# A change to a kernel

A Trainium2 kernel in raw Bass. Each change is traced through the code before it is run; then its result is given, and at the end why.

## The inputs

From the reference program:

~~~python
kernel_name = 'mk_decoder_postln_d1_seqx_r8_446aa3'
~~~

The reference program's inputs, by name, type and shape:

~~~text
x: float32 [8, 256, 128]
ctx_1024: float32 [8, 512, 128]
mask_BxS2_bk0: bool [8, 512]
L0_attn_q_proj_weight: float32 [128, 128]
L0_attn_k_proj_weight: float32 [128, 128]
L0_attn_v_proj_weight: float32 [128, 128]
L0_attn_o_proj_weight: float32 [128, 128]
L0_xattn_g1: float32 [128]
L0_xattn_b1: float32 [128]
L0_xattn_g2: float32 [128]
L0_xattn_b2: float32 [128]
L0_xattn_Wq: float32 [128, 1024]
L0_xattn_Wkv: float32 [128, 2048]
L0_xattn_Wout: float32 [1024, 128]
L0_ffn_w_router: float32 [128, 8]
L0_ffn_w1: float32 [8, 128, 256]
L0_ffn_w3: float32 [8, 128, 256]
L0_ffn_w2: float32 [8, 256, 128]
L0_ffn_sw1: float32 [128, 256]
L0_ffn_sw3: float32 [128, 256]
L0_ffn_sw2: float32 [256, 128]
~~~

## The kernel

This version passes the check below. Parts that the changes do not touch are left out, as marked.

~~~python
from contextlib import ExitStack
from functools import partial
import concourse.bass as bass
from concourse import mybir
ALU = mybir.AluOpType
ACT = mybir.ActivationFunctionType
AX = mybir.AxisListType
F32 = mybir.dt.float32
F32R = mybir.dt.float32r
U8 = mybir.dt.uint8
U32 = mybir.dt.uint32
P = 128
BANK = 512
SLOTS = 3
O_BANK = 2 * SLOTS
BIG = 1e30
EPS = 1e-5
class Shared:
    pass
class Order:
    def __init__(self, batches, units, starts):
        self.batches = batches
        due = []
        for kind, (count, first) in starts.items():
            for i in range(count):
                at = first + i * units / count
                due.append((at % units, kind, int(-(at // units)), i))
        due.sort(key=lambda d: d[0])
        self.steps = [d[1:] for d in due]
        assert all(-1 <= rel <= 1 for _, rel, _ in self.steps)
    def window(self, w):
        return [s for s in self.steps if 0 <= w + s[1] < self.batches]
    def run(self, engine, emit, unroll):
        def one(w, value):
            for kind, rel, i in self.window(w):
                emit(kind, value + rel, (w + rel) % 2, i)
        one(-1, -1)
        one(0, 0)
        with engine.Fori(0, (self.batches - 2) // unroll) as turn:
            for n in range(unroll):
                one(1 + n, turn * unroll + 1 + n)
        one(self.batches - 1, self.batches - 1)
        one(self.batches, self.batches)
class Turns:
    def __init__(self, order, kinds, places):
        self.batches, self.places = order.batches, places
        self.mine = [s for s in order.steps if s[0] in kinds]
        assert len(self.mine) % places == 0
        self.at = {(kind, i): n for n, (kind, _, i) in enumerate(self.mine)}
    def place(self, kind, i):
        return self.at[kind, i] % self.places
    def before(self, kind, batch, i):
        while True:
            n = self.at[kind, i]
            rel = self.mine[n][1]
            kind, rel2, i = self.mine[n - self.places]
            batch = batch + (rel2 - rel - (n < self.places))
            if not isinstance(batch, int) or 0 <= batch < self.batches:
                return kind, batch, i
            if batch < -2:
                return None
def hold(dve, place):
    dve.memset(place, 0.0)
def wait(engine, semaphore, count):
    if not isinstance(count, int) or count > 0:
        engine.wait_ge(semaphore, count)
def decoder_layer(nc, x, ctx, mask, wq, wk, wv, wo, g1, b1, g2, b2, xwq, xwkv, xwout,
                  w_router, w1, w3, w2, sw1, sw3, sw2, out):
    B, S, D = x.shape
    C = ctx.shape[1]
    T = S // P
    CT = C // P
    KT = CT + T
    KEYS = C + S
    SH = 16
    SD = D // SH
    SG = 4
    XH = 16
    XD = xwq.shape[1] // XH
    PAIRS = XH // 2
    INNER = XH * XD
    E, _, HID = w1.shape
    HB = HID // P
    NE = E + 1
    assert D == P and XD == 64 and SD == 8 and S == 2 * P and HB == 2
    top = ExitStack()
    def sem(name):
        return top.enter_context(nc.semaphore(name))
    def sb(stack, name, shape, dt=F32):
        return stack.enter_context(nc.sbuf_tensor(name, shape, dt))
    with top:
        ps = top.enter_context(nc.psum_tensor("ps", [P, 8, BANK], F32))
        def slot(s, n=2 * BANK, at=0):
            return ps[:, 2 * s:2 * s + 2, :].rearrange("p a b -> p (a b)")[:, at:at + n]
# ... lines 95 to 121 left out
        m.sw1, m.sw3, m.sw2, m.B, m.S, m.D = sw1, sw3, sw2, B, S, D
        m.T, m.C, m.CT, m.KT, m.KEYS, m.SH = T, C, CT, KT, KEYS, SH
        m.SD, m.SG, m.XH, m.XD, m.PAIRS, m.INNER = SD, SG, XH, XD, PAIRS, INNER
# ... lines 125 to 145 left out
    def per_tile(a, everything):
        v = a[:, :].rearrange("p (b k) -> p b k", k=KT)
        return v if everything else v[:, :, CT:KT]
# ... lines 149 to 153 left out
            def link(instruction):
                count[0] += 1
                instruction.then_inc(chain, 1)
                dve.wait_ge(chain, count[0])
            def moments(everything):
                st = rows if everything else rows[:, :, CT:KT, :]
                me, ve, mo, vo = (st[:, :, :, i] for i in (1, 2, 4, 5))
                m, v, t = (per_tile(a, everything) for a in (mean, var, tmp))
                link(dve.tensor_tensor(t, me, mo, ALU.subtract))
                link(dve.tensor_tensor(t, t, t, ALU.mult))
                link(dve.tensor_tensor(v, ve, vo, ALU.add))
                link(dve.tensor_scalar(v, v, 1.0 / P, EPS, ALU.mult, ALU.add))
                link(dve.tensor_scalar(t, t, 0.25, None, ALU.mult))
                link(dve.tensor_tensor(m, me, mo, ALU.add))
                link(dve.tensor_scalar(m, m, 0.5, None, ALU.mult))
                dve.tensor_tensor(v, v, t, ALU.add).then_inc(var_ready, 1)
            def reciprocal_root(n, everything):
                v, t, r = (per_tile(a, everything) for a in (var, tmp, rstd))
                dve.wait_ge(std_ready, n)
                link(dve.reciprocal(r, r))
                link(dve.tensor_tensor(t, r, r, ALU.mult))
                link(dve.tensor_tensor(t, t, v, ALU.mult))
                link(dve.tensor_scalar(t, t, -0.5, 1.5, ALU.mult, ALU.add))
                link(dve.tensor_tensor(r, r, t, ALU.mult))
            def at(i):
                return (i // T) * KT + CT + i % T
# ... lines 180 to 201 left out
        def _(act):
            for n, everything in enumerate(rounds):
                act.wait_ge(var_ready, n + 1)
                nc.scalar.activation(per_tile(rstd, everything), per_tile(var, everything),
                                     ACT.Sqrt).then_inc(std_ready, 1)
                if n == 0:
                    act.wait_ge(bias_ready, 1)
                    for i in range(1, tiles, 2):
                        at = (i // T) * KT + CT + i % T
                        nc.scalar.activation(state[:, i, :], state[:, i, :], ACT.Identity, scale=rstd[:, at:at + 1],
                                             bias=tmp[:, at:at + 1]).then_inc(act_tiles, 1)
        if out is not None:
            @block.sync
            def _(sp):
                rows_out = out.rearrange("b (j p) d -> p (b j) d", p=P)
                step = 2 * T
                for i in range(0, tiles, step):
                    sp.wait_ge(chain, 12 + (i + step) // 2)
                    sp.wait_ge(act_tiles, (i + step) // 2)
                    sp.dma_start(rows_out[:, i:i + step, :], state[:, i:i + step, :]).then_inc(stored, 16)
                sp.wait_ge(stored, 16 * (tiles // step))
def self_attention(nc, sem, sb, ps, m):
    B, S, D, T, C, CT, KT = m.B, m.S, m.D, m.T, m.C, m.CT, m.KT
    SH, SD, SG, INNER = m.SH, m.SD, m.SG, m.INNER
    ident, state, stats, gb = m.ident, m.state, m.stats, m.gb
    ctx_all, keep_all, wout, w_rt = m.ctx_all, m.keep_all, m.wout, m.w_rt
    SCALE = float(SD) ** -0.5
    HG = SH // SG
    PV_COLS = 3 * P
    RING = 8
    MASKED = 4
    BANKS = 6
    def bank(s, n=BANK, at=0):
        return ps[:, s, at:at + n]
# ... lines 236 to 274 left out
    cross_lo = sem("a_cross_lo")
    full = {k: sem(f"a_{k}_full") for k in ("T", "K", "Q", "V", "S", "PT", "R", "OUT")}
    xh_done, x_ready = sem("a_xh_done"), sem("a_x_ready")
    kh_done, k_ready = sem("a_kh_done"), sem("a_k_ready")
# ... lines 279 to 291 left out
    def taken(kind, batch, i):
        if kind == "PT":
            return (pt_dve if i % 2 else pt_act), batch * (SH // 2) + i // 2 + 1
        semaphore, per, steps = {
            "T": (x_ready, 1, 1), "K": (k_ready, SG, 1), "Q": (q_ready, SG, 1), "V": (v_ready, T, 1),
            "S": (masked_ready, SH * T, T), "R": (rsum_t_ready, SG, 1), "OUT": (added, 1, 1)}[kind]
        return semaphore, batch * per + (i + 1) * steps
    pe_order = Order(B, SH, {
        "S": (SH, -0.5), "PT": (SH, 4.75), "K": (SG, -3.5), "Q": (SG, -4), "V": (T, -4),
        "T": (1, -5), "R": (SG, 9.75), "PV": (SG, 9.5), "OUT": (1, 24)})
    dve_order = Order(B, SH, {
        "S": (SH, -0.5), "K": (SG, -3.5), "Q": (SG, -4.25), "PT": (SH // 2, 5.5),
        "XLO": (1, -5.25), "RECIP": (SG, 5.75), "NORM": (SG, 10), "OUT": (1, 23.5),
        "STATS": (1, 28), "V": (T, -4.5)})
    act_order = Order(B, SH, {
        "EXP": (SH, 3), "PT": (SH // 2, 6.75), "K": (SG, -1.75), "Q": (SG, -3), "R": (SG, 11.25),
        "T": (1, -3.5)})
    pool_order = Order(B, SH, {
        "Q_HEAD": (SH, 1.25), "WIDE": (SG, 10.75)})
    banks = Turns(pe_order, full, BANKS)
    x_rows = m.x.rearrange("b (j p) d -> b p j d", p=P)
    with nc.Block() as block:
# ... lines 314 to 317 left out
            def load(kind, b, par, i):
                wait(sp, added, b - 1)
                wait(sp, loaded_x, 16 * b)
                sp.dma_start(x_in[:, par, :, :], x_rows[b]).then_inc(loaded_x, 16)
# ... lines 322 to 330 left out
        def _(pool):
# ... lines 332 to 345 left out
            def emit(kind, b, par, i):
                if kind == "Q_HEAD":
# ... lines 348 to 350 left out
                    pool.tensor_tensor(q_head[:, i % 4, :], q_parts[:, g % 2, :].bitcast(F32),
                                       head_of[:, i % HG:i % HG + 1].broadcast_to([P, S]),
                                       ALU.mult).then_inc(q_head_ready, 1)
                if kind == "WIDE":
                    n = b * SG + i
                    wait(pool, full["R"], n - 1)
# ... lines 357 to 363 left out
        def _(act):
# ... lines 365 to 377 left out
            def emit(kind, b, par, i):
# ... lines 379 to 381 left out
                if kind in ("K", "Q"):
# ... lines 383 to 385 left out
                    nc.scalar.activation(round_kq[:, "KQ".index(kind), :], bank(banks.place(kind, i), S),
                                         ACT.Copy).then_inc(done, 1)
                if kind == "EXP":
                    n, g = b * SH + i, i // HG
                    wait(act, full["PT"], n - 3)
                    if i % HG == 0:
                        wait(act, rsum_ready, b * SG + g - 1)
                    for j, (lo, hi) in enumerate(((0, P), (P, PV_COLS))):
                        act.wait_ge(masked_ready, T * n + j + 1)
                        r = i % MASKED
                        nc.scalar.activation(probs[:, i % 4, lo:hi], masked[:, r, lo:hi], ACT.Exp,
                                             scale=-1.0, bias=low[:, r, j:j + 1],
                                             accum_out=sums[:, g % 2, j, i % HG:i % HG + 1]).then_inc(exp_done, 1)
                if kind == "PT":
                    g, h = 2 * i // HG, 2 * i
                    act.wait_ge(full["PT"], b * SH + h + 1)
                    wait(act, pv_done, b * SG + g - 1)
                    nc.scalar.activation(probs_t[:, h % RING, :], bank(banks.place("PT", h), PV_COLS),
                                         ACT.Copy).then_inc(pt_act, 1)
                if kind == "R":
# ... lines 406 to 410 left out
        def _(dve):
            count = [0]
            def link(instruction):
                count[0] += 1
                instruction.then_inc(setup, 1)
                dve.wait_ge(setup, count[0])
# ... lines 417 to 439 left out
            dve.wait_ge(loaded_b, 16)
            def emit(kind, b, par, i):
                if kind == "V":
                    dve.wait_ge(full["V"], b * T + i + 1)
                    wait(dve, pv_done, (b - 1) * SG + 1)
                    dve.tensor_copy(vals[:, par, i, :, 0:SD],
                                    bank(banks.place("V", i), D).rearrange("p (h c) -> p h c", h=SH)).then_inc(v_ready, 1)
                if kind == "XLO":
                    dve.wait_ge(xh_done, b + 1)
                    dve.tensor_tensor(xt_lo[:, par, :], bank(banks.place("T", 0), S),
                                      xt_hi[:, par, :].bitcast(F32), ALU.subtract).then_inc(x_ready, 1)
                if kind == "K":
                    dve.wait_ge(kh_done, b * SG + i + 1)
                    wait(dve, full["S"], (b - 1) * SH + HG * (i + 1))
                    dve.scalar_tensor_tensor(out=k_parts[:, i, :], in0=round_kq[:, 0, :].bitcast(F32),
                                             scalar=part[:, 0:1], in1=bank(banks.place("K", i), S),
                                             op0=ALU.mult, op1=ALU.add).then_inc(k_ready, 1)
                if kind == "Q":
                    dve.wait_ge(qh_done, b * SG + i + 1)
                    wait(dve, q_head_ready, b * SH + HG * (i - 1))
                    dve.scalar_tensor_tensor(out=q_parts[:, i % 2, :], in0=round_kq[:, 1, :].bitcast(F32),
                                             scalar=part[:, 1:2], in1=bank(banks.place("Q", i), S),
                                             op0=ALU.mult, op1=ALU.add).then_inc(q_ready, 1)
                if kind == "S":
                    n, s, r = b * SH + i, banks.place("S", i), i % MASKED
                    dve.wait_ge(consts, 5)
                    dve.wait_ge(full["S"], n + 1)
                    wait(dve, exp_done, T * (n + 1 - MASKED))
                    hold(dve, spare[:, r:r + 1])
                    for j, (lo, hi) in enumerate(((0, P), (P, PV_COLS))):
                        dve.tensor_tensor_reduce(masked[:, r, lo:hi], bank(s, hi - lo, j * S),
                                                 causal[:, S - (hi - lo):S], 1.0, 3e38, ALU.add, ALU.min,
                                                 low[:, r, j:j + 1]).then_inc(masked_ready, 1)
                if kind == "PT":
                    g, h = 2 * i // HG, 2 * i + 1
                    dve.wait_ge(full["PT"], b * SH + h + 1)
                    wait(dve, pv_done, b * SG + g - 1)
                    dve.tensor_copy(probs_t[:, h % RING, :], bank(banks.place("PT", h), PV_COLS)).then_inc(pt_dve, 1)
                if kind == "RECIP":
                    n = b * SG + i
                    dve.wait_ge(exp_done, T * HG * (n + 1))
                    wait(dve, wide_ready, n - 1)
                    dve.reciprocal(rsum[:, i % 2, :, :], sums[:, i % 2, :, :]).then_inc(rsum_ready, 1)
                if kind == "NORM":
                    n = b * SG + i
                    dve.wait_ge(rsum_t_ready, n + 1)
                    dve.wait_ge(pv_done, n + 1)
                    if i == 0:
                        wait(dve, full["OUT"], b)
                    dve.tensor_tensor(heads_t[:, i, :], ps[:, O_BANK + i % 2, 0:S], rsum_t[:, i % 2, :],
                                      ALU.mult).then_inc(heads_ready, 1)
                if kind == "OUT":
                    dve.wait_ge(full["OUT"], b + 1)
                    dve.tensor_tensor(state[:, bass.ds(b * T, T), :],
                                      bank(banks.place("OUT", 0), T * D).rearrange("p (t d) -> p t d", t=T),
                                      x_in[:, par, :, :], ALU.add).then_inc(added, 1)
                if kind == "STATS":
                    for j in range(CT):
                        dve.bn_stats(stats[:, bass.ds(b * KT + j, 1), :], ctx_all[:, bass.ds(b * CT + j, 1), :])
                    dve.wait_ge(added, b + 1)
                    for j in range(T):
                        last = dve.bn_stats(stats[:, bass.ds(b * KT + CT + j, 1), :], state[:, bass.ds(b * T + j, 1), :])
                    last.then_inc(measured, 1)
            dve_order.run(dve, emit, 2)
        @block.tensor
        def _(pe):
            pe.wait_ge(consts, 4)
            pe.wait_ge(loaded_w, 64)
            for i in range(3):
                last = nc.tensor.transpose(bank(0, P, i * P), raw[:, i, :], ident[:, :])
            last.then_inc(wt_full, 1)
            pe.wait_ge(setup, 4)
            for g in range(SG):
                last = nc.tensor.transpose(bank(2, P, g * P),
                                           wo_pad[:, 4 * g:4 * g + 4, :].rearrange("p h c -> p (h c)"), ident[:, :])
            last.then_inc(wt_full, 1)
            def emit(kind, b, par, i):
                if kind in full:
                    s = banks.place(kind, i)
                    earlier = banks.before(kind, b, i)
                    if earlier:
                        wait(pe, *taken(*earlier))
                if kind == "T":
                    pe.wait_ge(loaded_x, 16 * (b + 1))
                    for j in range(T):
                        last = nc.tensor.transpose(bank(s, P, j * P), x_in[:, par, j, :], ident[:, :])
                    last.then_inc(full["T"], 1)
                if kind in ("K", "Q", "V"):
                    pe.wait_ge(weights, 1)
                    pe.wait_ge(x_ready, b + 1)
                if kind in ("K", "Q"):
                    wh, wl = (a[:, i, :, :].rearrange("p r c -> p (r c)")
                              for a in ((ak_hi, ak_lo) if kind == "K" else (aq_hi, aq_lo)))
                    nc.tensor.matmul(bank(s, S), wh, xt_hi[:, par, :], start=True, stop=False)
                    nc.tensor.matmul(bank(s, S), wh, xt_lo[:, par, :], start=False, stop=False)
                    nc.tensor.matmul(bank(s, S), wl, xt_hi[:, par, :], start=False, stop=True).then_inc(full[kind], 1)
                if kind == "V":
                    wh, wl = wt_hi[:, 2, :], wt_lo[:, 2, :]
                    xh, xl = (a[:, par, i * P:(i + 1) * P] for a in (xt_hi, xt_lo))
                    nc.tensor.matmul(bank(s, D), xh, wh, start=True, stop=False)
                    nc.tensor.matmul(bank(s, D), xh, wl, start=False, stop=False)
                    nc.tensor.matmul(bank(s, D), xl, wh, start=False, stop=True).then_inc(full["V"], 1)
                if kind == "S":
                    pe.wait_ge(k_ready, b * SG + i // HG + 1)
                    pe.wait_ge(q_head_ready, b * SH + i + 1)
                    for j in range(T):
                        last = nc.tensor.matmul(bank(s, S, j * S), q_head[:, i % 4, j * P:(j + 1) * P],
                                                k_parts[:, i // HG, :], start=True, stop=True)
                    last.then_inc(full["S"], 1)
                if kind == "PT":
                    pe.wait_ge(exp_done, T * (b * SH + i + 1))
                    for j in range(3):
                        last = nc.tensor.transpose(bank(s, P, j * P), probs[:, i % 4, j * P:(j + 1) * P], ident[:, :])
                    last.then_inc(full["PT"], 1)
                if kind == "PV":
                    n = b * SG + i
                    pe.wait_ge(pt_act, (n + 1) * HG // 2)
                    pe.wait_ge(pt_dve, (n + 1) * HG // 2)
                    pe.wait_ge(v_ready, T * (b + 1))
                    wait(pe, heads_ready, n - 1)
                    for kt, lo in ((0, 0), (1, P)):
                        for j in range(HG):
                            h = i * HG + j
                            last = nc.tensor.matmul(ps[32 * j:32 * j + 32, O_BANK + i % 2, lo:S],
                                                    vals[:, par, kt, h, :],
                                                    probs_t[:, h % RING, kt * S:kt * S + S - lo],
                                                    start=(kt == 0), stop=(kt == 1), skip_group_check=True)
                    last.then_inc(pv_done, 1)
                if kind == "R":
                    pe.wait_ge(wide_ready, b * SG + i + 1)
                    for j in range(T):
                        last = nc.tensor.transpose(bank(s, P, j * P),
                                                   rsum_wide[:, i % 2, j, :, :].rearrange("p h c -> p (h c)"), ident[:, :])
                    last.then_inc(full["R"], 1)
                if kind == "OUT":
                    pe.wait_ge(weights, 2)
                    pe.wait_ge(heads_ready, SG * (b + 1))
                    for j in range(T):
                        for g in range(SG):
                            last = nc.tensor.matmul(bank(s, D, j * D), heads_t[:, g, j * P:(j + 1) * P], wo_t[:, g, :],
                                                    start=(g == 0), stop=(g == SG - 1))
                    last.then_inc(full["OUT"], 1)
            pe_order.run(pe, emit, 2)
    mem.close()
def cross_attention(nc, sem, sb, ps, slot, m):
    B, S, D, T, C, CT, KT, KEYS = m.B, m.S, m.D, m.T, m.C, m.CT, m.KT, m.KEYS
    XH, XD, PAIRS = m.XH, m.XD, m.PAIRS
    ident, state, stats, mean, rstd, gb = m.ident, m.state, m.stats, m.mean, m.rstd, m.gb
    UNITS = XH * T
    Q_SCALE = -float(XD) ** -0.5
    mem = ExitStack()
    bar = sb(mem, "bar", [P, 2, KEYS])
    normed = sb(mem, "normed", [P, KT, D])
    y = sb(mem, "y", [P, KEYS])
    k_raw = sb(mem, "k_raw", [P, KEYS])
    y_hi = sb(mem, "y_hi", [P, 2, KEYS], F32R)
    y_lo = sb(mem, "y_lo", [P, 2, KEYS], F32R)
    vals = sb(mem, "xvals", [P, 2, KT, 4 * XD])
    k_parts = sb(mem, "xk_parts", [P, 2, 2, KEYS], F32R)
    q_parts = sb(mem, "xq_parts", [P, 2, 2, S], F32R)
    masked = sb(mem, "xmasked", [P, 4, KEYS])
    spare = sb(mem, "xspare", [P, 4])
    low = sb(mem, "xlow", [P, 4])
    probs = sb(mem, "xprobs", [P, 4, KEYS])
    sums = sb(mem, "xsums", [P, 4, 2, T])
    rsum = sb(mem, "xrsum", [P, 2, 2, T])
    rsum_wide = sb(mem, "xrsum_wide", [P, 2, T, 2, XD])
    rsum_t = sb(mem, "xrsum_t", [P, 2, S])
    probs_t = sb(mem, "xprobs_t", [P, 4, KT, T, P])
    heads_t = sb(mem, "xheads_t", [P, PAIRS, S])
    bar_zeroed = sem("x_bar_zeroed")
    bar_ready = sem("x_bar_ready")
    normed_ready = sem("x_normed_ready")
    full = {k: sem(f"x_{k}_full") for k in ("TC", "TX", "K", "Q", "V", "S0", "S1", "PT", "R", "OUT")}
    yc_ready, yx_ready = sem("x_yc_ready"), sem("x_yx_ready")
    yh_done, y_split = sem("x_yh_done"), sem("x_y_split")
    k_out = sem("x_k_out")
    kh_done, k_ready = sem("x_kh_done"), sem("x_k_ready")
    qh_done, q_ready = sem("x_qh_done"), sem("x_q_ready")
    v_ready = sem("x_v_ready")
    masked_ready = sem("x_masked_ready")
    exp_done = sem("x_exp_done")
    pt_act, pt_dve = sem("x_pt_act"), sem("x_pt_dve")
    rsum_ready = sem("x_rsum_ready")
    wide_ready = sem("x_wide_ready")
    rsum_t_ready = sem("x_rsum_t_ready")
    pv_done = sem("x_pv_done")
    heads_ready = sem("x_heads_ready")
    added = sem("x_added")
    measured = sem("x_measured")
    def taken(kind, batch, i):
        if kind == "PT":
            return (pt_dve if i % 2 else pt_act), batch * (UNITS // 2) + i // 2 + 1
        if kind in ("S0", "S1"):
            return masked_ready, batch * UNITS + 2 * i + "01".index(kind[1]) + 1
        semaphore, per = {
            "TC": (yc_ready, 1), "TX": (yx_ready, 1), "K": (k_out, PAIRS), "Q": (q_ready, PAIRS),
            "V": (v_ready, PAIRS), "R": (rsum_t_ready, PAIRS), "OUT": (added, 1)}[kind]
        return semaphore, batch * per + i + 1
    pe_order = Order(B, UNITS, {
        "S0": (UNITS // 2, -2.25), "S1": (UNITS // 2, -2.25), "K": (PAIRS, -5.75), "Q": (PAIRS, -7.25), "V": (PAIRS, -4),
        "R": (PAIRS, 5.25), "PV": (PAIRS, 5), "PT": (UNITS, 0.75), "OUT": (1, 37.75),
        "TC": (1, -23), "TX": (1, -26)})
    dve_order = Order(B, UNITS, {
        "S": (UNITS, -1.75), "Q": (PAIRS, -6), "HI": (PAIRS, -4.25), "RECIP": (PAIRS, 2.5),
        "NORM": (PAIRS, 9.25), "PT": (UNITS // 2, 2.25), "OUT": (1, 38.5), "NORMED": (1, -26.75),
        "BAR": (1, -26), "Y": (1, -19)})
    act_order = Order(B, UNITS, {
        "K": (PAIRS, -5), "Q": (PAIRS, -6.75), "V": (PAIRS, -3.25), "R": (PAIRS, 5.5),
        "PT": (UNITS // 2, 1.25), "EXP": (UNITS, -1), "TC": (1, -22.75), "TX": (1, -26)})
    pool_order = Order(B, UNITS, {
        "LO": (PAIRS, -17.5), "WIDE": (PAIRS, -9.25), "Y": (1, -25)})
    NARROW = ("Q", "R", "TX", "OUT")
    wide = Turns(pe_order, [k for k in full if k not in NARROW], SLOTS)
    narrow = Turns(pe_order, NARROW, 1)
    NARROW_BANK, HEADS_BANK = O_BANK, O_BANK + 1
    def narrow_bank(n, at=0):
        return ps[:, NARROW_BANK, at:at + n]
    with nc.Block() as block:
        @block.gpsimd
        def _(pool):
            turns = Turns(pool_order, ("LO", "Y", "WIDE"), 1)
            def finished(kind, batch, i):
                semaphore, per = {"LO": (k_ready, PAIRS), "Y": (y_split, 1), "WIDE": (wide_ready, PAIRS)}[kind]
                return semaphore, batch * per + i + 1
            def emit(kind, b, par, i):
                earlier = turns.before(kind, b, i)
                if earlier:
                    wait(pool, *finished(*earlier))
                if kind == "LO":
                    pool.wait_ge(kh_done, b * PAIRS + i + 1)
                    pool.tensor_tensor(k_parts[:, i % 2, 1, :], k_raw[:, :],
                                       k_parts[:, i % 2, 0, :].bitcast(F32), ALU.subtract).then_inc(k_ready, 1)
                if kind == "Y":
                    pool.wait_ge(yh_done, b + 1)
                    pool.tensor_tensor(y_lo[:, par, :], y[:, :], y_hi[:, par, :].bitcast(F32),
                                       ALU.subtract).then_inc(y_split, 1)
                if kind == "WIDE":
                    n = b * PAIRS + i
                    pool.wait_ge(rsum_ready, n + 1)
                    wait(pool, full["R"], n - 1)
                    for j in range(T):
                        last = pool.tensor_tensor(rsum_wide[:, i % 2, j, :, :],
                                                  m.ones[:, 0:P].rearrange("p (a c) -> p a c", c=XD),
                                                  rsum[:, i % 2, :, j:j + 1].broadcast_to([P, 2, XD]), ALU.mult)
                    last.then_inc(wide_ready, 1)
            pool_order.run(pool, emit, 2)
        @block.scalar
        def _(act):
            def emit(kind, b, par, i):
                if kind in ("TC", "TX"):
                    act.wait_ge(full[kind], b + 1)
                    wait(act, y_split, b)
                    lo, hi, g, ready = {"TC": (0, C, 0, yc_ready), "TX": (C, KEYS, 2, yx_ready)}[kind]
                    nc.scalar.activation(y[:, lo:hi], (narrow_bank(hi - lo) if kind == "TX" else slot(wide.place(kind, 0), hi - lo)), ACT.Identity,
                                         scale=gb[:, g:g + 1], bias=gb[:, g + 1:g + 2]).then_inc(ready, 1)
                if kind == "K":
                    act.wait_ge(full["K"], b * PAIRS + i + 1)
                    wait(act, k_ready, b * PAIRS + i)
                    nc.scalar.activation(k_raw[:, :], slot(wide.place("K", i), KEYS), ACT.Copy).then_inc(k_out, 1)
                if kind == "Q":
                    act.wait_ge(full["Q"], b * PAIRS + i + 1)
                    wait(act, full["S1"], b * XH + 2 * (i - 1))
                    nc.scalar.activation(q_parts[:, i % 2, 0, :], narrow_bank(S),
                                         ACT.Copy, scale=Q_SCALE).then_inc(qh_done, 1)
                if kind == "V":
                    act.wait_ge(full["V"], b * PAIRS + i + 1)
                    wait(act, pv_done, b * PAIRS + i // 2 * 2 - 2)
                    half = slice(i % 2 * (KT // 2), (i % 2 + 1) * (KT // 2))
                    nc.scalar.activation(vals[:, i // 2 % 2, half, :].rearrange("p k c -> p (k c)"),
                                         slot(wide.place("V", i), KT // 2 * 4 * XD), ACT.Copy).then_inc(v_ready, 1)
                if kind == "EXP":
                    pair, n = i // 4, b * UNITS + i
                    wait(act, full["PT"], n - 3)
                    if i % 4 == 0:
                        wait(act, rsum_ready, b * PAIRS + pair - 3)
                    act.wait_ge(masked_ready, n + 1)
                    nc.scalar.activation(probs[:, i % 4, :], masked[:, i % 4, :], ACT.Exp, scale=-1.0,
                                         bias=low[:, i % 4:i % 4 + 1],
                                         accum_out=sums[:, pair % 4, i % 2, i // 2 % 2:i // 2 % 2 + 1]).then_inc(exp_done, 1)
                if kind == "PT":
                    act.wait_ge(full["PT"], b * UNITS + 2 * i + 1)
                    wait(act, pv_done, b * PAIRS + i // 2 - 1)
                    nc.scalar.activation(probs_t[:, 2 * (i // 2 % 2), :, i % 2, :],
                                         slot(wide.place("PT", 2 * i), KEYS).rearrange("p (k t) -> p k t", k=KT),
                                         ACT.Copy).then_inc(pt_act, 1)
                if kind == "R":
                    act.wait_ge(full["R"], b * PAIRS + i + 1)
                    wait(act, heads_ready, b * PAIRS + i - 1)
                    nc.scalar.activation(rsum_t[:, i % 2, :], narrow_bank(S), ACT.Copy).then_inc(rsum_t_ready, 1)
            act_order.run(act, emit, 2)
        @block.vector
        def _(dve):
            dve.memset(bar[:, :, C:KEYS], 0.0).then_inc(bar_zeroed, 1)
            def emit(kind, b, par, i):
                if kind == "NORMED":
                    wait(dve, full["TX"], b)
                    wait(dve, full["TC"], b)
                    for j in range(KT):
                        src = (m.ctx_all[:, bass.ds(b * CT + j, 1), :] if j < CT
                               else state[:, bass.ds(b * T + j - CT, 1), :])
                        last = dve.tensor_scalar(normed[:, j:j + 1, :], src, mean[:, bass.ds(b * KT + j, 1)],
                                                 rstd[:, bass.ds(b * KT + j, 1)], ALU.subtract, ALU.mult)
                    last.then_inc(normed_ready, 1)
                if kind == "BAR":
                    wait(dve, masked_ready, (b - 1) * UNITS)
                    dve.tensor_scalar(bar[:, par:par + 1, 0:C], m.keep_all[:, bass.ds(b, 1), :].bitcast(U8), -BIG, BIG,
                                      ALU.mult, ALU.add).then_inc(bar_ready, 1)
                if kind == "Y":
                    dve.wait_ge(yc_ready, b + 1)
                    dve.wait_ge(yx_ready, b + 1)
                    dve.tensor_copy(y_hi[:, par, :], y[:, :]).then_inc(yh_done, 1)
                if kind == "HI":
                    dve.wait_ge(k_out, b * PAIRS + i + 1)
                    wait(dve, full["S1"], b * XH + 2 * (i - 1))
                    dve.tensor_copy(k_parts[:, i % 2, 0, :], k_raw[:, :]).then_inc(kh_done, 1)
                if kind == "Q":
                    dve.wait_ge(qh_done, b * PAIRS + i + 1)
                    dve.scalar_tensor_tensor(out=q_parts[:, i % 2, 1, :], in0=narrow_bank(S),
                                             scalar=Q_SCALE, in1=q_parts[:, i % 2, 0, :].bitcast(F32),
                                             op0=ALU.mult, op1=ALU.subtract).then_inc(q_ready, 1)
                if kind == "S":
                    n = b * UNITS + i
                    dve.wait_ge(bar_zeroed, 1)
                    if i == 0:
                        dve.wait_ge(bar_ready, b + 1)
                    dve.wait_ge(full["S1"], b * XH + i // 2 + 1)
                    wait(dve, exp_done, n - 3)
                    hold(dve, spare[:, i % 4:i % 4 + 1])
                    dve.tensor_tensor_reduce(masked[:, i % 4, :], slot(wide.place(f"S{i % 2}", i // 2), KEYS), bar[:, par, :], 1.0, 3e38,
                                             ALU.add, ALU.min, low[:, i % 4:i % 4 + 1]).then_inc(masked_ready, 1)
                if kind == "PT":
                    dve.wait_ge(full["PT"], b * UNITS + 2 * i + 2)
                    wait(dve, pv_done, b * PAIRS + i // 2 - 1)
                    dve.tensor_copy(probs_t[:, 2 * (i // 2 % 2) + 1, :, i % 2, :],
                                    slot(wide.place("PT", 2 * i + 1), KEYS).rearrange("p (k t) -> p k t", k=KT)
                                    ).then_inc(pt_dve, 1)
                if kind == "RECIP":
                    n = b * PAIRS + i
                    dve.wait_ge(exp_done, 4 * (n + 1))
                    wait(dve, wide_ready, n - 1)
                    dve.reciprocal(rsum[:, i % 2, :, :], sums[:, i % 4, :, :]).then_inc(rsum_ready, 1)
                if kind == "NORM":
                    n = b * PAIRS + i
                    dve.wait_ge(rsum_t_ready, n + 1)
                    dve.wait_ge(pv_done, n + 1)
                    if i == 0:
                        wait(dve, full["OUT"], b)
                    dve.tensor_tensor(heads_t[:, i, :], ps[:, HEADS_BANK, 0:S], rsum_t[:, i % 2, :],
                                      ALU.mult).then_inc(heads_ready, 1)
                if kind == "OUT":
                    dve.wait_ge(full["OUT"], b + 1)
                    tokens = state[:, bass.ds(b * T, T), :]
                    dve.tensor_tensor(tokens, narrow_bank(T * D).rearrange("p (t d) -> p t d", t=T), tokens,
                                      ALU.add).then_inc(added, 1)
                    dve.wait_ge(added, b + 1)
                    for j in range(T):
                        last = dve.bn_stats(stats[:, bass.ds(b * KT + CT + j, 1), :], state[:, bass.ds(b * T + j, 1), :])
                    last.then_inc(measured, 1)
            dve_order.run(dve, emit, 2)
        @block.tensor
        def _(pe):
            wk_hi, wk_lo, wv_hi, wv_lo = m.wk_hi, m.wk_lo, m.wv_hi, m.wv_lo
            def emit(kind, b, par, i):
                if kind in full:
                    turns = narrow if kind in NARROW else wide
                    s = turns.place(kind, i)
                    earlier = turns.before(kind, b, i)
                    if earlier:
                        wait(pe, *taken(*earlier))
                if kind in ("TC", "TX"):
                    pe.wait_ge(normed_ready, b + 1)
                    for n, j in enumerate(range(CT) if kind == "TC" else range(CT, KT)):
                        last = nc.tensor.transpose((narrow_bank if kind == "TX" else partial(slot, s))(P, n * P), normed[:, j, :], ident[:, :])
                    last.then_inc(full[kind], 1)
                if kind == "K":
                    pe.wait_ge(y_split, b + 1)
                    wh, wl = (a[:, i * P:(i + 1) * P] for a in (wk_hi, wk_lo))
                    for lo, hi in ((0, C), (C, KEYS)):
                        o = slot(s, hi - lo, lo)
                        nc.tensor.matmul(o, wh, y_hi[:, par, lo:hi], start=True, stop=False)
                        nc.tensor.matmul(o, wh, y_lo[:, par, lo:hi], start=False, stop=False)
                        last = nc.tensor.matmul(o, wl, y_hi[:, par, lo:hi], start=False, stop=True)
                    last.then_inc(full["K"], 1)
                if kind == "Q":
                    pe.wait_ge(y_split, b + 1)
                    wh, wl = (a[:, i * P:(i + 1) * P] for a in (m.wq_hi, m.wq_lo))
                    nc.tensor.matmul(narrow_bank(S), wh, y_hi[:, par, C:KEYS], start=True, stop=False)
                    nc.tensor.matmul(narrow_bank(S), wh, y_lo[:, par, C:KEYS], start=False, stop=False)
                    nc.tensor.matmul(narrow_bank(S), wl, y_hi[:, par, C:KEYS], start=False, stop=True
                                     ).then_inc(full["Q"], 1)
                if kind == "V":
                    pe.wait_ge(y_split, b + 1)
                    cols = slice(i // 2 * 4 * XD, (i // 2 + 1) * 4 * XD)
                    for n in range(KT // 2):
                        j = i % 2 * (KT // 2) + n
                        yh, yl = (a[:, par, j * P:(j + 1) * P] for a in (y_hi, y_lo))
                        o = slot(s, 4 * XD, n * 4 * XD)
                        nc.tensor.matmul(o, yh, wv_hi[:, cols], start=True, stop=False)
                        nc.tensor.matmul(o, yh, wv_lo[:, cols], start=False, stop=False)
                        last = nc.tensor.matmul(o, yl, wv_hi[:, cols], start=False, stop=True)
                    last.then_inc(full["V"], 1)
                if kind == "S1":
                    pair, t = i // 2, i % 2
                    pe.wait_ge(k_ready, b * PAIRS + pair + 1)
                    pe.wait_ge(q_ready, b * PAIRS + pair + 1)
                    places = wide.place("S0", i), s
                    for lo, hi in ((0, C), (C, KEYS)):
                        for n, (qp, kp) in enumerate(((0, 0), (0, 1), (1, 0))):
                            for h in range(2):
                                rows = slice(h * XD, (h + 1) * XD)
                                last = nc.tensor.matmul(slot(places[h], hi - lo, lo),
                                                        q_parts[rows, pair % 2, qp, t * P:(t + 1) * P],
                                                        k_parts[rows, pair % 2, kp, lo:hi], start=n == 0, stop=n == 2)
                    last.then_inc(full["S1"], 1)
                if kind == "PT":
                    pe.wait_ge(exp_done, b * UNITS + i + 1)
                    for j in range(KT):
                        last = nc.tensor.transpose(slot(s, P, j * P), probs[:, i % 4, j * P:(j + 1) * P], ident[:, :])
                    last.then_inc(full["PT"], 1)
                if kind == "PV":
                    n = b * PAIRS + i
                    pe.wait_ge(pt_act, 2 * (n + 1))
# ... lines 863 to 873 left out
                if kind == "R":
# ... lines 875 to 878 left out
                    last.then_inc(full["R"], 1)
                if kind == "OUT":
                    pe.wait_ge(heads_ready, PAIRS * (b + 1))
                    for t in range(T):
                        for pair in range(PAIRS):
                            last = nc.tensor.matmul(narrow_bank(D, t * D), heads_t[:, pair, t * P:(t + 1) * P],
                                                    m.wout[:, pair, :], start=(pair == 0), stop=(pair == PAIRS - 1))
                    last.then_inc(full["OUT"], 1)
            pe_order.run(pe, emit, 2)
    mem.close()
def experts(nc, sem, sb, ps, slot, m):
    B, S, D, T, CT, KT, E, NE, HID, HB = m.B, m.S, m.D, m.T, m.CT, m.KT, m.E, m.NE, m.HID, m.HB
    ident, state, stats, w_rt, w_up, w_down = m.ident, m.state, m.stats, m.w_rt, m.w_up, m.w_down
    TILES = B * T
# ... lines 893 to 922 left out
    def taken(kind, batch, i):
        if kind == "H":
            return hidden_ready, batch * NE + i + 1
        return summed, (batch * NE + i + 1) * T
    LAG = 2
# ... lines 928 to 931 left out
        def _(pool):
            for e in range(E):
                last = pool.memset(index[:, :, e:e + 1], float(e - E))
            last.then_inc(index_ready, 1)
            for e in range(NE):
                pool.wait_ge(up_hi_done, e + 1)
                pool.tensor_tensor(up_lo[:, :, e, :], w_up[:, :, e, :], up_hi[:, :, e, :].bitcast(F32),
                                   ALU.subtract).then_inc(up_ready, 1)
# ... lines 940 to 951 left out
            def emit(kind, b, par, i):
                if kind == "H":
                    n, s = b * NE + i, slots.place(kind, i)
                    act.wait_ge(full["H"], n + 1)
                    wait(act, hidden_ready, n - 2)
                    nc.scalar.activation(silu[:, i % 3, :],
                                         slot(s, HB * S), ACT.Silu).then_inc(silu_done, 1)
# ... lines 959 to 962 left out
            def link(instruction):
                count[0] += 1
                instruction.then_inc(chain, 1)
                dve.wait_ge(chain, count[0])
# ... lines 967 to 1062 left out
INPUTS = ["x", "ctx_1024", "mask_BxS2_bk0", "L0_attn_q_proj_weight", "L0_attn_k_proj_weight",
# ... lines 1064 to 1066 left out
def kernel(**inputs):
# ... lines 1068 to 1072 left out
    for name in INPUTS:
# ... lines 1074 to 1077 left out
        args.append(nc.dram_tensor(f"in_{name}", a.shape, mybir.dt.from_np(a.dtype), kind="ExternalInput").ap())
    out = nc.dram_tensor("out", inputs["x"].shape, F32, kind="ExternalOutput").ap()
# ... lines 1080 to 1082 left out
~~~

## The check

Each version is built for the chip and then run in the instruction-level simulator with its race detector on. The run must end, and the outputs must be finite and agree with the reference within bounds. A version can fail by a data race, a semaphore race, a deadlock, NaN or inf, wrong values, a read of memory that it has not written, or a refusal by the build. The simulator fills memory that was never written with NaN and refuses most reads of bytes that still belong to an earlier tile.

## Change 1, to the kernel above

~~~diff
--- before.py
+++ after.py
@@ -637,18 +637,18 @@
             "V": (v_ready, PAIRS), "R": (rsum_t_ready, PAIRS), "OUT": (added, 1)}[kind]
         return semaphore, batch * per + i + 1
     pe_order = Order(B, UNITS, {
-        "S0": (UNITS // 2, -2.25), "S1": (UNITS // 2, -2.25), "K": (PAIRS, -5.75), "Q": (PAIRS, -7.25), "V": (PAIRS, -4),
-        "R": (PAIRS, 5.25), "PV": (PAIRS, 5), "PT": (UNITS, 0.75), "OUT": (1, 37.75),
-        "TC": (1, -23), "TX": (1, -26)})
+        "S0": (UNITS // 2, -2.25), "S1": (UNITS // 2, -2.25), "PT": (UNITS, -0.15), "Q": (PAIRS, -6.05),
+        "K": (PAIRS, -5.95), "V": (PAIRS, -5.05), "PV": (PAIRS, 3.95), "R": (PAIRS, 4.95),
+        "OUT": (1, 36.5), "TC": (1, -23), "TX": (1, -26)})
     dve_order = Order(B, UNITS, {
-        "S": (UNITS, -1.75), "Q": (PAIRS, -6), "HI": (PAIRS, -4.25), "RECIP": (PAIRS, 2.5),
-        "NORM": (PAIRS, 9.25), "PT": (UNITS // 2, 2.25), "OUT": (1, 38.5), "NORMED": (1, -26.75),
+        "S": (UNITS, -1.85), "Q": (PAIRS, -5.6), "HI": (PAIRS, -5), "RECIP": (PAIRS, 2.6),
+        "NORM": (PAIRS, 5.5), "PT": (UNITS // 2, 1.2), "OUT": (1, 37.25), "NORMED": (1, -26.75),
         "BAR": (1, -26), "Y": (1, -19)})
     act_order = Order(B, UNITS, {
-        "K": (PAIRS, -5), "Q": (PAIRS, -6.75), "V": (PAIRS, -3.25), "R": (PAIRS, 5.5),
-        "PT": (UNITS // 2, 1.25), "EXP": (UNITS, -1), "TC": (1, -22.75), "TX": (1, -26)})
+        "K": (PAIRS, -5.4), "Q": (PAIRS, -5.8), "V": (PAIRS, -4.6), "R": (PAIRS, 5.2),
+        "PT": (UNITS // 2, 0.2), "EXP": (UNITS, -1.4), "TC": (1, -22.5), "TX": (1, -25.3)})
     pool_order = Order(B, UNITS, {
-        "LO": (PAIRS, -17.5), "WIDE": (PAIRS, -9.25), "Y": (1, -25)})
+        "LO": (PAIRS, -4.5), "WIDE": (PAIRS, 2.75), "Y": (1, -18.75)})
     NARROW = ("Q", "R", "TX", "OUT")
     wide = Turns(pe_order, [k for k in full if k not in NARROW], SLOTS)
     narrow = Turns(pe_order, NARROW, 1)
~~~

### Trace

1. Hunk by hunk; there is one hunk, four dictionaries in `cross_attention`.
 - `pe_order`: PT 0.75 to -0.15, Q -7.25 to -6.05, K -5.75 to -5.95, V -4 to -5.05, PV 5 to 3.95, R 5.25 to 4.95, OUT 37.75 to 36.5, and the insertion order. It alters the PSUM places in `wide` (3 slots) and the order of turns in `narrow` (1 bank).
 - `dve_order`: S, Q, HI, RECIP, NORM, PT and OUT move.
 - `act_order`: all kinds move.
 - `pool_order`: LO -17.5 to -4.5, WIDE -9.25 to 2.75, Y -25 to -18.75.
 - No semaphore, buffer or shape changes.

2. Legality of the numbers. UNITS = 16*2 = 32 and PAIRS = 8. A step stands at `first + i * units / count`, and `rel` must lie in -1..1, so times lie in [-32, 64). The extremes are NORMED at -26.75 and OUT at 37.25. `wide` holds TC 1 + K 8 + V 8 + S0 16 + S1 16 + PT 32 = 81 steps, divisible by 3. S0 and S1 share -2.25+2i exactly, and S0 is inserted first, so the stable sort keeps S0 before S1 in adjacent slots. Both assertions hold.

3. Method. A step of batch b stands at 32b + at on its engine. If every wait points to an earlier time, no cycle exists; an inversion needs its own examination. Times below are modulo 4 in a middle period.

4. Wide slots on PE, with the evacuation that frees each: PT(u1) 0.85→1.2; S0 1.75→2.15; S1 1.75→3.15; PT(u2) 1.85→2.2; K 2.05→2.6; PT(u3) 2.85→3.2; V 2.95→3.4; S0 3.75→4.15; S1 3.75→5.15; PT(u0) 3.85→4.2. Each waits for the step three back. PT(u2) needs 1.2, V needs 2.2, S0 at 3.75 needs 2.6, S1 needs 3.2, PT(u0) needs 3.4, and the next PT at 4.85 needs 4.15: all earlier. Two are inverted: K at 2.05 needs the DVE S of unit 0 at 2.15, and PT(u3) at 2.85 needs the DVE S of unit 1 at 3.15.

5. Does K waiting on S(u0) close a cycle? On DVE, S(u0) waits `full["S1"]` (PE 1.75, ahead of K) and `exp_done` n-3, four units back. DVE work ahead of it includes S(u3) at 1.15 (PE -0.25), PT at 1.2 (PE 0.85) and NORM at 1.5 (act R 1.2, PV of the preceding half turn). None needs K or later. K simply slips to just after 2.15, and act K at 2.6 still follows.

6. Does PT(u3) waiting on S(u1) close a cycle? DVE ahead of 3.15 holds Q 2.4, RECIP 2.6 and HI 3.0. HI needs `k_out` from act K, which needs PE K, ahead of PT(u3) on PE. Q needs act Q, from PE Q at 1.95. RECIP needs EXP at 1.6. DVE PT(u3), which does need this PE step, stands at 3.2, after S(u1). So PT(u3) slips to about 3.16, V right behind it, before act V at 3.4 and S0 at 3.75. No cycle; the margin is the order S 3.15 before PT 3.2.

7. TC once a window, at 9.0 (1.0 mod 4) after PT at 0.85. Three back is S1, freed by DVE S(u3) at 1.15: inverted. That S needs S1 from PE -0.25 and DVE work before 1.15; DVE PT at 1.2 comes later. TC slips to 1.16; act TC is at 1.5. Then S0 needs PT(u0) (0.2), S1 needs PT(u1) (1.2), PT(u2) at 1.85 needs TC at 1.5. Closed.

8. Narrow bank: R(7) 0.95, Q(2) 1.95, OUT(b-1) 4.5, R(0) 4.95, Q(3) 5.95, TX(b+1) 6.0, R(1) 8.95, Q(4) 9.95. Inverted: R(0) needs `added` from DVE OUT at 5.25, and TX needs `q_ready` from DVE Q(3) at 6.4.
 DVE before OUT: S 5.15 (PE 3.75) and PT 5.2 (PE 4.85, ahead of R(0)). NORM(0), which needs R(0), is at 5.5, after OUT. R(0) slips to about 5.26 and act R follows before EXP at 5.6.
 DVE before Q(3), after OUT: NORMED 5.25 (TX and TC of the batch before it), NORM(0) 5.5 (R(0), PV), BAR 6.0, S 6.15 (PE 5.75). Act Q at 6.2 has EXP 5.6 and perhaps PT (PE 5.85) before it; act TX is at 6.7. None needs this TX. PE K(3) at 6.05 slips behind TX, and act K at 6.6 still follows. Closed.

9. Ties. DVE OUT 37.25 and NORMED -26.75 both reduce to 5.25; OUT is inserted first. OUT writes `state` of b-1, NORMED reads `state` of b+1: disjoint rows, and NORMED's waits on TX and TC of the batch before it point a full window back. On act, K ties with EXP(u0) at 2.6 and Q with PT at 2.2, where rounding may choose either order. K and EXP both need only DVE S(u0) or PE K; Q and PT need PE 1.95 and 1.85. Either order runs.

10. K path. HI -5+4p, LO -4.5+4p, S1 -2.25+4p. Act K waits `k_ready` for LO p-1 at -8.5+4p, protecting `k_raw` from both readers. HI waits S1 through pair p-2, protecting `k_parts`. Pool now runs WIDE(p) after LO(p+1) and before LO(p+2) at 3.5+4p; WIDE needs RECIP(p) at 2.6+4p and LO(p+2) needs HI at 3.0+4p. Pool Y at -18.75 follows DVE Y at -19, which follows act TC -22.5 and TX -25.3.

11. Reused buffers. `y_hi` parity: the last V of b-2 is before TX(b) on PE; matmuls complete in program order as the Trainium skill's TensorE page states, and TX leads through `yx_ready` to Y. `sums`: EXP of pair p waits RECIP p-4. `probs_t`: act and DVE PT wait PV through p-2. `vals`: act V waits `pv_done` through two groups back (8g-8.05 against 8g-4.6). `rsum_t`: act R waits NORM p-2. `heads_t`: NORM(0) at 5.5 waits the previous OUT at 4.5, which needs NORM(7) at 1.5. Every protection is an explicit count.

12. PV at 3.95+4p needs act PT 2.2, DVE PT 3.2, V from 8g-0.6, and NORM(p-1) at 1.5+4p for the heads bank. Some of its waits, and those of R, are left out. The old order had PV(p+1) at 9+4p beside NORM(p) at 9.25+4p on another engine, and that wait now points backward in time.

13. Ends of the loop. In window -1 and window B, `before` skips batches that do not exist and returns an older occupant, freed earlier still, or None where there is none. Inside `Fori` the narrow step before R(7) is Q(1), giving batch w, in range. Wide predecessors across the edge are S0, S1, PT of batch w. No invalid count arises.

14. Weighing. Five inversions exist (K, PT(u3), TC, R(0), TX) and each resolves by a small slip. The riskiest is PT(u3) reusing the slot of S1; it is closed by DVE's S standing before PT, and by `wait(pe, *taken(*earlier))` ordering the access. The forecast is a pass, with leftover doubt in the unprinted PV and R lines.

Verdict before the run: it passes the check (chance of passing: 88 in 100).

### Result

The version passed the check.

## Why change 1 passed

A near version deadlocked:

~~~text
DeadlockException: Deadlock detected!
simulate(): machine quiescent with 9 timeline(s) still parked — deadlock:
  Core 0: DVE waits for ACT, ACT waits for PE, PE waits for DVE.
  The program has branches, so an instruction said to be still to come may never run.
  Core 0: DVE is stuck at I-5932 (TensorScalarPtr, kernel.py:758): x_qh_done (Sem166) is 3 and must be >= 4. ACT I-4645 (Activation, kernel.py:703) would add 1, but comes 3 instructions after I-4641, where ACT is stuck; 28 more instructions would add to it.
[cut]
~~~

From that version to this one:

~~~diff
--- before.py
+++ after.py
@@ -647,5 +647,5 @@
     act_order = Order(B, UNITS, {
         "K": (PAIRS, -5.4), "Q": (PAIRS, -5.8), "V": (PAIRS, -4.6), "R": (PAIRS, 5.2),
-        "PT": (UNITS // 2, 0.2), "EXP": (UNITS, -1.4), "TC": (1, -22.75), "TX": (1, -26)})
+        "PT": (UNITS // 2, 0.2), "EXP": (UNITS, -1.4), "TC": (1, -22.5), "TX": (1, -25.3)})
     pool_order = Order(B, UNITS, {
         "LO": (PAIRS, -4.5), "WIDE": (PAIRS, 2.75), "Y": (1, -18.75)})
~~~

The tightest place is the single narrow PSUM bank. On PE, Q(3) stands at -6.05+12 = 5.95 and the next batch's TX at 32-26 = 6.0. TX must wait for Q(3)'s `q_ready`. DVE produces that at 6.4, after waiting `qh_done`, which ACT's Q(3) increments at -5.8+12 = 6.2. ACT must therefore reach Q(3) before it blocks on TX's `full[kind]`. `"TX": (1, -25.3)` puts ACT's TX at 6.7 and keeps that order.

The near version had `"TX": (1, -26)`, so ACT's TX stood at 6.0, ahead of its Q(3). The message fits: DVE lacks the fourth `x_qh_done`, which is Q(3) of batch 0; the Activation that would add it comes three instructions after the one where ACT is stuck, and ACT waits for PE. That I-4641 is the TX wait is likely; the message does not name it. The cycle is ACT TX, PE TX, DVE Q(3), ACT Q(3).

The starting kernel also had TX at -26, but its ACT Q(3) stood at -6.75+12 = 5.25, before TX. Moving TC from 9.25 to 9.5 crosses no ACT step: R is at 9.2, EXP at 9.6. The deciding rule, that each engine meets its waits in its own emitted order, comes from the code and the message.

On a chip. No chip run of this version is shown, and a pass in the simulator leaves that open.

The trace in hindsight. Step 8 decided it: it finds the TX inversion and places "Act Q at 6.2" before "act TX is at 6.7", the very order the near version broke.

Step 9 is false in "need only": EXP also waits `full["PT"]` and, for `i % 4 == 0`, `rsum_ready`. Those point to earlier steps, so the tie still closes. Step 11 is false in "Every protection is an explicit count": DVE's Y has no count for the readers of `y_hi`; PE program order and the TX chain protect it, as that step itself says. Step 14 ranks PT(u3) riskiest; the near run shows TX against Q(3) breaking.

Step 12 rested on left-out PV and R lines; the pass settles that doubt for the simulator.

To carry over. When per-engine step times are retuned around a one-place buffer, check for each reuse that the evacuating engine emits the old occupant's step before the step that waits for the new occupant.
